# A change to a kernel

A Trainium2 kernel in raw Bass. Each change is traced through the code before it is run; then its result is given, and at the end why.

## The inputs

From the reference program:

~~~python
kernel_name = 'mk_vit_tower_cls_d1_tok_img256_84b0ac'
~~~

The reference program's inputs, by name, type and shape:

~~~text
x: float32 [16, 512, 512, 1]
cls_tok: float32 [1, 1, 256]
L0_tok_pos_emb: float32 [4096, 64]
L0_tok_dense_w: float32 [256, 256]
L0_tok_dense_b: float32 [256]
L0_attn_W_Q: float32 [256, 256]
L0_attn_W_K: float32 [256, 256]
L0_attn_W_V: float32 [256, 256]
L0_ffn_router_w: float32 [8, 256]
L0_ffn_w1: float32 [8, 256, 256]
L0_ffn_b1: float32 [8, 256]
L0_ffn_w2: float32 [8, 256, 256]
L0_ffn_b2: float32 [8, 256]
~~~

## The kernel

This version passes the check below. Parts that the changes do not touch are left out, as marked.

~~~python
from contextlib import ExitStack
import numpy as np
import concourse.bass as bass
from concourse import mybir
F32 = mybir.dt.float32
F32R = mybir.dt.float32r
U32 = mybir.dt.uint32
I32 = mybir.dt.int32
BF16 = mybir.dt.bfloat16
ALU = mybir.AluOpType
ACT = mybir.ActivationFunctionType
AX = mybir.AxisListType
P = 128
IMG, PATCH = 512, 16
B = 16
D = 256
KC = D // P
S = (IMG // PATCH) ** 2
TILES = 4
W = TILES * P
NJ = S // W
NB = B * NJ
E = 8
GAMMA = 0.96875
DECAY = GAMMA ** P
EPS = 1e-5
TOKENS = B * (S + 1)
REC = D + 16
AT_SHARE, AT_ROW = D, D + E
REGION = TOKENS + W
DUMMY = E
NX = (2 * TOKENS + E * (W - 1)) // W
STEPS = 4
NX = -(-NX // STEPS) * STEPS
# ... lines 35 to 43 stand in the diff
    with top:
        def sem(name):
            return top.enter_context(nc.semaphore(name))
        def wait(eng, s, value):
            if not isinstance(value, int) or value > 0:
                eng.wait_ge(s, value)
        def sb(name, shape, dt=F32):
            return top.enter_context(nc.sbuf_tensor(name, shape, dt))
        pair = [top.enter_context(nc.psum_tensor(f"pair{n}", [P, 2, 512], F32)) for n in range(4)]
# ... lines 53 to 58 stand in the diff
        cls_scattered, pads_stored = sem("cls_scattered"), sem("pads_stored")
        arrivals = [(s, SCATTERS * B) for s in scattered] + [(cls_scattered, 32), (pads_stored, PADS)]
# ... lines 61 to 72 stand in the diff
            return ctx.enter_context(nc.sbuf_tensor(name, shape, dt))
        mask_sb = sb("mask_sb", [P, P])
        iota_sb = sb("iota_sb", [P, E])
        before_sb = sb("before_sb", [P, 2, P])
        before_bf = sb("before_bf", [P, 2, P], BF16)
        rows_sb = sb("rows_sb", [P, NJ, TILES])
# ... lines 79 to 81 left out
        numbers_sb = sb("numbers_sb", [P, NX])
# ... lines 83 to 141 left out
        fuller = sb("fuller", [P, E, MOST])
        blocks_of = sb("blocks_of", [P, E])
        blocks_to = sb("blocks_to", [P, E])
        ones = sb("ones", [P, E])
        past, past_blocks = (buf[:, 0, :, :].rearrange("p a n -> p (a n)")[:, 0:NX * E]
                             .rearrange("p (x e) -> p x e", e=E) for buf in (by_cos, by_sin))
# ... lines 148 to 153 stand in the diff
        s0 = sb("s0", [P, 1])
        loaded = sem("loaded")
        x_loaded, x_hi_done, x_lo_done = sem("x_loaded"), sem("pixels_hi_done"), sem("pixels_lo_done")
        dense_split = sem("dense_split")
        half_set = sem("half_set")
        qkv_split = sem("qkv_split")
# ... lines 160 to 181 left out
        place_steps = sem("place_steps")
        row_done, begun, pad_done = sem("row_done"), sem("begun"), sem("pad_done")
        table = sem("table")
        raw_loaded = sem("raw_loaded")
        cls_mm, cls_qkv, cls_state = sem("cls_mm"), sem("cls_qkv"), sem("cls_state")
        cls_score, split_hi = sem("cls_score"), sem("split_hi")
# ... lines 188 to 194 stand in the diff
            return (j + d) % NJ
        def image(i, j, d):
            return i + (j + d) // NJ
        def lives(i, j, d):
            return not isinstance(i, int) or 0 <= NJ * i + j + d < NB
        def own(i, j, d=0):
            return NJ * i + j + d + 1
# ... lines 202 to 223 left out
        def _(sp):
            for dst, src in ((ident_sb[:, :], ident), (mask_sb[:, :], mask), (iota_sb[:, :], iota),
                             (h0[:, 0, 0, :], cls_rows), (router_sb[:, :, :], router_fm),
                             (dense_sb[:, :, :], dense_w.rearrange("(k p) n -> p k n", p=P)),
                             (bias_sb[:, :], dense_b), (pos_sb[:, :, :], pos_fm),
                             (qkv_sb[:, 0, :, :], wq.rearrange("(k p) n -> p k n", p=P)),
                             (qkv_sb[:, 1, :, :], wk.rearrange("(k p) n -> p k n", p=P)),
# ... lines 231 to 237 stand in the diff
                wait(sp, x_hi_done, own(i, j, -1))
                wait(sp, x_lo_done, own(i, j, -1))
                sp.dma_start(x_sb[:, :, :], x_fm[bass.ds(NJ * i + j, 1)].rearrange("a p k t -> (a p) k t"))\
                    .then_inc(x_loaded, 16)
            def store_r(i, j):
                sp.wait_ge(r_done, both(i, j))
                sp.dma_start(out[bass.ds(i * (S + 1) + 1 + j * W, W)].rearrange("(c p) n -> p c n", p=P),
# ... lines 245 to 251 left out
            for b in range(NX - MIN_X):
                sp.dma_start(records[E * REGION + b * W:E * REGION + (b + 1) * W].rearrange("(p c) n -> p c n", p=P),
                             pad[:, :, :]).then_inc(pads_stored, 16)
            sp.dma_start(out[TOKENS:TOKENS + W].rearrange("(p c) n -> p c n", p=P), pad[:, :, 0:D]).then_inc(pads_stored, 16)
            for e in range(E):
                for m, w in enumerate((w1, w2)):
                    sp.dma_start(raw[:, e, m, :, :], w[e].rearrange("(k p) n -> p k n", p=P)).then_inc(raw_loaded, 16)
# ... lines 259 to 265 left out
            for e in range(E):
                end = nc.values_load(end_of[0:1, e:e + 1], engines=[sp.engine], min_val=e * REGION,
                                     max_val=e * REGION + TOKENS)
                sp.dma_start(records[bass.ds(end, W)].rearrange("(p c) n -> p c n", p=P), pad[:, :, :])\
# ... lines 270 to 275 left out
        def _(pe):
            def split_product(dst, x, w, x_stationary):
                passes = [(k, a, b) for k in range(KC) for a, b in ((0, 1), (1, 0), (0, 0))]
                for n, (k, a, b) in enumerate(passes):
                    lhs, rhs = (x[a](k), w[b](k)) if x_stationary else (w[b](k), x[a](k))
                    mm = pe.matmul(dst, lhs, rhs, start=(n == 0), stop=(n == len(passes) - 1))
                return mm
            def half_bank(buf, c, width=D):
                return buf[:, c // 2, (c % 2) * D:(c % 2) * D + width]
            def transpose_tiles(src, dst, ready, base, tiles, done):
                for k in range(KC):
                    for c in range(tiles):
                        if k == 0:
                            pe.wait_ge(ready, base + c + 1)
                        mm = pe.transpose(dst[:, k, c * P:(c + 1) * P], src[:, c, k * P:(k + 1) * P], ident_sb[:, :])
                    mm.then_inc(done, 1)
            def project(i, j):
# ... lines 293 to 295 left out
                for c in range(TILES):
                    x = [lambda k, half=half: half[:, k, c * P:(c + 1) * P] for half in (x_hi, x_lo)]
                    w = [lambda k, half=half: half[:, k, :] for half in (dense_hi, dense_lo)]
                    mm = split_product(half_bank(pair[0], c), x, w, True)
                    if c % 2:
                        mm.then_inc(h0_mm, 1)
# ... lines 302 to 304 left out
            def qkv(i, j):
# ... lines 306 to 308 left out
                for m, dst, done in ((1, pair[1], k_mm), (0, pair[0], q_mm)):
# ... lines 310 to 314 left out
                    for f in range(KC):
                        w = [lambda k, half=half: half[:, m, k, f * P:(f + 1) * P] for half in (qkv_hi, qkv_lo)]
                        split_product(dst[:, f, :], x, w, False).then_inc(done, 1)
                wait(pe, z_done, states_through(i, j, -1))
                for c in range(TILES):
                    x = [lambda k, half=half: half[:, k, c * P:(c + 1) * P] for half in (a_hi, a_lo)]
                    w = [lambda k, half=half: half[:, 2, k, :] for half in (qkv_hi, qkv_lo)]
                    mm = split_product(half_bank(pair[2], c), x, w, True)
                    if c % 2:
                        mm.then_inc(v_mm, 1)
            def scores(i, j):
                pe.wait_ge(rope_done, 2 * own(i, j))
                for c in range(TILES):
                    for k in range(KC):
                        mm = pe.matmul(pair[1][:, 0, c * P:(c + 1) * P], k_sb[:, k, c * P:(c + 1) * P],
                                       q_sb[:, j, k, c * P:(c + 1) * P], start=(k == 0), stop=(k == KC - 1))
                mm.then_inc(s_mm, 1)
                pe.wait_ge(v_done, 2 * own(i, j))
                for c in range(TILES):
                    for k in range(KC):
                        mm = pe.transpose(pair[2][:, c // 2, (c % 2) * D + k * P:(c % 2) * D + (k + 1) * P],
                                          k_sb[:, k, c * P:(c + 1) * P], ident_sb[:, :])
                    if c % 2:
                        mm.then_inc(kt_mm, 1)
            def state_steps(i, j):
                pe.wait_ge(p_done, own(i, j))
                pe.wait_ge(placed, both(i, j, -2))
                for c in state_tiles(j):
                    if c % 2 == 0:
                        pe.wait_ge(kt_done, 2 * own(i, j, -1) + 1 + c // 2)
                    for k in range(KC):
                        mm = pe.matmul(pair[1 + c // 2][:, c % 2, k * D:(k + 1) * D],
                                       kt_sb[:, c, k * P:(k + 1) * P], v_sb[:, j, c, :], start=True, stop=True)
                    mm.then_inc(dz_mm, 1)
            def retention(i, j):
                pe.wait_ge(p_done, own(i, j))
                for c in range(TILES):
# ... lines 352 to 356 left out
                    mm = pe.matmul(half_bank(pair[3], c), p_sb[:, c, :], v_sb[:, j, c, :], start=False, stop=True)
                    if c % 2:
                        mm.then_inc(o_mm, 1)
# ... lines 360 to 366 left out
            def logits(src, tiles):
                for c in range(tiles):
                    for k in range(KC):
                        mm = pe.matmul(pair[0][:, 0, c * E:(c + 1) * E], src[:, k, c * P:(c + 1) * P],
                                       router_sb[:, k, :], start=(k == 0), stop=(k == KC - 1))
                mm.then_inc(lg_mm, 1)
            def ranks(parts):
                dst = pair[1][:, 1, 0:(TILES + 1) * E]
                pe.matmul(dst[:, 0:TILES * E], before_bf[0:parts, 0, :],
                          taken[0:parts, :, :].rearrange("p c e -> p (c e)"), start=True, stop=False)
                for c in range(TILES - 1):
                    later = TILES - 1 - c
                    pe.matmul(dst[:, (c + 1) * E:TILES * E].rearrange("p (c e) -> p c e", e=E),
                              before_bf[0:parts, 1, :], taken[0:parts, c:c + 1, :].to_broadcast([parts, later, E]),
                              start=False, stop=(c == TILES - 2))
                for c in range(TILES):
                    mm = pe.matmul(dst[:, TILES * E:], before_bf[0:parts, 1, :], taken[0:parts, c, :],
                                   start=(c == 0), stop=(c == TILES - 1))
                mm.then_inc(rank_mm, 1)
            pe.wait_ge(loaded, LOADS)
            for c in range(S // P):
                for k in range(KC):
                    mm = pe.matmul(half_bank(pair[c // TILES], c % TILES), pos_sb[:, k, c * P:(c + 1) * P],
                                   dense_sb[:, k, :], start=(k == 0), stop=(k == KC - 1))
            mm.then_inc(posw_mm, 1)
# ... lines 392 to 395 left out
            for m in range(3):
                x = [lambda k, half=half: half[:, k, 0:P] for half in (a_hi, a_lo)]
                w = [lambda k, half=half: half[:, m, k, :] for half in (qkv_hi, qkv_lo)]
                mm = split_product(half_bank(pair[2], m), x, w, True)
            mm.then_inc(cls_mm, 1)
            pe.wait_ge(cls_qkv, 3)
            for k in range(KC):
                mm = pe.matmul(pair[3][:, 0, k * D:(k + 1) * D], k0[0:1, k * P:(k + 1) * P], v0[0:1, :],
                               start=True, stop=True)
            mm.then_inc(cls_mm, 1)
# ... lines 406 to 444 left out
        def _(act):
            def copy_banks(dst, src, need, count, done):
                for m in range(2):
                    act.wait_ge(need, count + m + 1)
                    act.activation(dst(m), src[:, m, :], ACT.Copy).then_inc(done, 1)
            def high_x(i, j):
# ... lines 451 to 453 left out
                act.activation(x_hi[:, :, :], x_sb[:, :, :], ACT.Copy).then_inc(x_hi_done, 1)
# ... lines 455 to 472 left out
            act.wait_ge(loaded, LOADS)
            act.activation(dense_hi[:, :, :], dense_sb, ACT.Copy).then_inc(dense_split, 1)
            for m in range(2):
                act.wait_ge(at_mm, m + 1)
                act.activation(a_hi[:, m, 0:P], pair[3][:, m, 0:P], ACT.Copy).then_inc(a_hi_done, 1)
            act.wait_ge(cls_mm, 1)
            act.activation(q0, pair[2][:, 0, 0:D], ACT.Copy).then_inc(cls_qkv, 1)
            act.activation(k0, pair[2][:, 0, D:2 * D], ACT.Copy).then_inc(cls_qkv, 1)
            act.activation(v0, pair[2][:, 1, 0:D], ACT.Copy).then_inc(cls_qkv, 1)
            act.wait_ge(cls_mm, 2)
            act.activation(z_sb[:, 0, :, :].rearrange("p k n -> p (k n)"), pair[3][:, 0, :], ACT.Copy)\
                .then_inc(cls_state, 1)
            for m in range(2):
                act.wait_ge(nt_mm, m + 1)
                act.activation(nt_sb[:, 1, m, 0:P], pair[0][:, m, 0:P], ACT.Copy).then_inc(nt_done, 1)
# ... lines 488 to 505 left out
        def _(dve):
            def take_moments(which, src, tiles, turn_no):
                for c in range(tiles):
                    ins = dve.bn_stats(stats[which][:, c, :], src[:, c, :])
                ins.then_inc(stats_done[which], 1)
                wait_apart(dve, stats_done[which], turn_no + 1)
                for c in range(tiles):
                    ins = dve.bn_aggr(moments[which][:, c, :], stats[which][:, c, :])
                ins.then_inc(moments_done[which], 1)
            def norm(which, src, dst, tiles, turn_no, free):
# ... lines 516 to 518 left out
                for c in range(tiles):
                    dve.tensor_scalar(dst[:, c, :], src[:, c, :], moments[which][:, c, 0:1], rstd[which][:, c:c + 1],
                                      ALU.subtract, ALU.mult).then_inc(normed[which], 1)
            def two_tiles(buf, m):
                return buf[:, 2 * m:2 * m + 2, :].rearrange("p c n -> p (c n)")
            def add_position(i, j):
                wait(dve, h1_done, 2 * both(i, j, -2))
                for m in range(2):
                    dve.wait_ge(h0_mm, 2 * own(i, j, -1) + m + 1)
                    dve.tensor_tensor(two_tiles(h0[:, j, :, :], m), pair[0][:, m, :],
                                      two_tiles(posw, 2 * j + m), ALU.add).then_inc(h0_done, 1)
# ... lines 530 to 534 left out
            def low_a(i, j):
                wait(dve, v_mm, 2 * own(i, j, -1))
                for m in range(2):
                    dve.wait_ge(a_hi_done, 2 * both(i, j, -1) + m + 1)
                    dve.tensor_tensor(a_lo[:, m, :], pair[3][:, m, :], a_hi[:, m, :].bitcast(F32), ALU.subtract)\
                        .then_inc(a_lo_done, 1)
            def rotate(i, j, m):
                src, mm, tables = ((pair[1], k_mm, 2), (pair[0], q_mm, 0))[m]
                wait(dve, rope_done, 2 * own(i, j, -1) - 1 + m)
                dve.wait_ge(mm, 2 * own(i, j))
                for dst, table in ((by_cos, tables), (by_sin, tables + 1)):
                    ins = dve.tensor_tensor(dst[:, m, :, :], src[:, :, :],
                                            rope_sb[:, table, j:j + 1, :].to_broadcast([P, 2, W]), ALU.mult)
                ins.then_inc(rope_mult, 1)
            def masked(i, j):
                dve.wait_ge(s_mm, own(i, j))
                wait(dve, o_mm, 2 * own(i, j, -1))
                dve.tensor_tensor(p_sb[:, :, :], pair[1][:, 0, :].rearrange("p (c n) -> p c n", c=TILES),
                                  mask_sb[:, :].unsqueeze(1).to_broadcast([P, TILES, P]), ALU.mult)\
                    .then_inc(p_done, 1)
            def states(i, j, tiles):
                for c in tiles:
# ... lines 557 to 560 left out
                    dve.scalar_tensor_tensor(z_sb[:, n + 1, :, :].rearrange("p k n -> p (k n)"),
                                             z_sb[:, n, :, :].rearrange("p k n -> p (k n)"), DECAY,
                                             pair[1 + c // 2][:, c % 2, :], ALU.mult, ALU.add).then_inc(z_done, 1)
            def after_retention(i, j):
                dve.wait_ge(r_done, both(i, j, -1))
                for m in range(2):
                    dve.wait_ge(o_mm, 2 * own(i, j, -1) + m + 1)
                    dve.tensor_tensor(two_tiles(h1, m), pair[3][:, m, :], two_tiles(h0[:, j, :, :], m), ALU.add)\
# ... lines 569 to 582 left out
            def router(tiles, turn_no, j):
# ... lines 584 to 586 left out
                def step(ins):
                    ins.then_inc(route, 1)
                    landed[0] = landed[0] + 1
                def steps_landed():
                    dve.wait_ge(route, landed[0])
                wait_apart(dve, lg_done, turn_no + 1)
                for c in range(tiles):
                    ins = dve.max(top8[:, c, :], lg[:, c, :])
                ins.then_inc(top_done, 1)
                dve.wait_ge(top_done, turn_no + 1)
                dve.tensor_tensor(below[:, T, :], lg[:, T, :], top8[:, T, 0:1].to_broadcast(shape), ALU.subtract)\
                    .then_inc(below_done, 1)
                for c in range(tiles):
                    ins = dve.max_index(idx8[:, c, :], top8[:, c, :], lg[:, c, :])
                ins.then_inc(idx_done, 1)
                dve.wait_ge(idx_done, turn_no + 1)
                step(dve.tensor_copy(idxf[:, T, :], idx8[:, T, 0:2]))
                steps_landed()
                experts = iota_sb[:, :].unsqueeze(1).to_broadcast(shape)
                step(dve.tensor_tensor(hit0[:, T, :], experts, idxf[:, T, 0:1].to_broadcast(shape), ALU.is_equal))
                step(dve.tensor_tensor(hit1[:, T, :], experts, idxf[:, T, 1:2].to_broadcast(shape), ALU.is_equal))
                dve.wait_ge(expo_done, turn_no + 1)
                step(dve.tensor_reduce(zsum[:, T], expo[:, T, :], AX.X, ALU.add))
                steps_landed()
                step(dve.reciprocal(zrec[:, T], zsum[:, T]))
                step(dve.tensor_tensor(hits[:, T, :], hit0[:, T, :], hit1[:, T, :], ALU.add))
                steps_landed()
                wait(dve, rank_mm, turn_no)
                step(dve.tensor_copy(taken[:, T, :], hits[:, T, :]))
                step(dve.tensor_tensor(prob[:, T, :], expo[:, T, :], zrec[:, T].unsqueeze(2).to_broadcast(shape),
                                       ALU.mult))
                steps_landed()
                step(dve.tensor_tensor(picked[:, T, :], prob[:, T, :], hits[:, T, :], ALU.mult))
                steps_landed()
                step(dve.tensor_reduce(psum2[:, T], picked[:, T, :], AX.X, ALU.add))
                steps_landed()
                step(dve.tensor_scalar(psum2[:, T], psum2[:, T], 1e-12, None, ALU.max))
                steps_landed()
                step(dve.reciprocal(prec2[:, T], psum2[:, T]))
                steps_landed()
                step(dve.tensor_tensor(rec[:, j, T, AT_SHARE:AT_SHARE + E], picked[:, T, :],
                                       prec2[:, T].unsqueeze(2).to_broadcast(shape), ALU.mult))
            def places(turn_no, j, buffer_free):
# ... lines 630 to 632 left out
                dve.tensor_tensor(place[:, :, :], ranked[:, 0:TILES, :],
                                  free[:, :].unsqueeze(1).to_broadcast([P, TILES, E]), ALU.add)\
                    .then_inc(place_steps, 1)
                dve.wait_ge(place_steps, base + 1)
                dve.tensor_tensor(free[:, :], ranked[:, TILES, :], free[:, :], ALU.add).then_inc(placed, 1)
                for n, hit in enumerate((hit0, hit1)):
                    dve.tensor_tensor(mine[:, n, :, :], place[:, :, :], hit[:, :, :], ALU.mult)\
                        .then_inc(place_steps, 1)
                dve.wait_ge(place_steps, base + 3)
                dve.tensor_reduce(minef[:, :, :], mine[:, :, :, :], AX.X, ALU.add).then_inc(place_steps, 1)
# ... lines 643 to 645 left out
            def output_rows(i, j):
                dve.wait_ge(place_steps, PLACE * both(i, j, -1))
                dve.tensor_copy(rec[:, j, :, AT_ROW:AT_ROW + 1].bitcast(U32), rows_sb[:, j, :].unsqueeze(2))\
                    .then_inc(row_done, 1)
                dve.wait_ge(row_done, 2 * own(i, j, -1) + 1)
                dve.tensor_scalar(rows_sb[:, j, :], rows_sb[:, j, :], float(S + 1), None, ALU.add).then_inc(row_done, 1)
            dve.memset(half[:, :], -0.5).then_inc(half_set, 1)
            dve.wait_ge(loaded, LOADS)
# ... lines 654 to 656 left out
            dve.tensor_tensor(dense_lo[:, :, :], dense_sb, dense_hi[:, :, :].bitcast(F32), ALU.subtract)\
# ... lines 658 to 667 left out
            dve.tensor_copy(pad[:, :, AT_ROW:AT_ROW + 1].bitcast(U32),
                            pad_row_sb[:, :].unsqueeze(2)).then_inc(pad_done, 1)
# ... lines 670 to 672 left out
            for c in range(S // P):
                ins = dve.tensor_tensor(posw[:, c, :], pair[c // 4][:, (c // 2) % 2, (c % 2) * D:(c % 2) * D + D],
                                        bias_sb[:, :], ALU.add)
            ins.then_inc(posw_done, 1)
            for m in range(2):
                dve.wait_ge(a_hi_done, m + 1)
                dve.tensor_tensor(a_lo[:, m, 0:P], pair[3][:, m, 0:P], a_hi[:, m, 0:P].bitcast(F32), ALU.subtract)\
                    .then_inc(a_lo_done, 1)
            dve.wait_ge(cls_qkv, 3)
            dve.tensor_tensor(qk0, q0, k0, ALU.mult).then_inc(cls_score, 1)
            dve.wait_ge(cls_score, 1)
            dve.tensor_reduce(s0[:, :], qk0, AX.X, ALU.add).then_inc(cls_score, 1)
            dve.wait_ge(cls_score, 2)
            dve.scalar_tensor_tensor(h1[:, 0, :], v0, s0[:, 0:1], h0[:, 0, 0, :], ALU.mult, ALU.add)\
# ... lines 687 to 731 left out
            def step(ins):
                ins.then_inc(table, 1)
                made[0] += 1
            def steps_landed():
                dve.wait_ge(table, made[0])
            def by_expert(buf, n):
                return buf[:, :].unsqueeze(1).to_broadcast([P, n, E])
            dve.wait_ge(placed, NB + 1)
            dve.wait_ge(rope_done, 2 * NB)
            step(dve.tensor_tensor(count[:, :], free[:, :], starts_sb[:, :], ALU.subtract))
            step(dve.tensor_copy(end_of[:, :], free[:, :]))
            steps_landed()
            step(dve.tensor_tensor(fuller[:, :, :], count[:, :].unsqueeze(2).to_broadcast([P, E, MOST]),
                                   steps_sb[:, :].unsqueeze(1).to_broadcast([P, E, MOST]), ALU.is_gt))
            steps_landed()
            step(dve.tensor_reduce(blocks_of[:, :], fuller[:, :, :], AX.X, ALU.add))
            steps_landed()
            step(dve.tensor_tensor_scan(blocks_to[:, :], ones[:, :], blocks_of[:, :], 0.0, ALU.mult, ALU.add))
            steps_landed()
            step(dve.tensor_tensor(past[:, :, :], numbers_sb[:, :].unsqueeze(2).to_broadcast([P, NX, E]),
                                   by_expert(blocks_to, NX), ALU.is_ge))
            steps_landed()
            step(dve.tensor_reduce(expert_f[:, :], past[:, :, :], AX.X, ALU.add))
            step(dve.tensor_tensor(past_blocks[:, :, :], past[:, :, :], by_expert(blocks_of, NX), ALU.mult))
            steps_landed()
            step(dve.tensor_reduce(skipped[:, :], past_blocks[:, :, :], AX.X, ALU.add))
            steps_landed()
            step(dve.tensor_tensor(skipped[:, :], numbers_sb[:, :], skipped[:, :], ALU.subtract))
            steps_landed()
            step(dve.tensor_scalar(skipped[:, :], skipped[:, :], float(W), None, ALU.mult))
            steps_landed()
# ... lines 763 to 769 stand in the diff
        @block.gpsimd
        def _(pool):
            def inverse_deviation(which, tiles, turn_no):
                wait_apart(pool, moments_done[which], turn_no + 1)
                pool.tensor_scalar(var_eps[which][:, 0:tiles], moments[which][:, 0:tiles, 1], EPS, None, ALU.add)\
# ... lines 775 to 778 left out
            def low_x(i, j):
                pool.wait_ge(x_hi_done, own(i, j))
                wait(pool, h0_mm, 2 * own(i, j, -1))
                pool.tensor_tensor(x_lo[:, :, :], x_sb[:, :, :], x_hi[:, :, :].bitcast(F32), ALU.subtract)\
                    .then_inc(x_lo_done, 1)
            def rotate(i, j, m):
                if m == 1:
                    wait(pool, o_mm, 2 * own(i, j, -2))
                    dst = q_sb[:, j, :, :]
                else:
                    wait(pool, kt_mm, 2 * own(i, j, -1))
                    dst = k_sb[:, :, :]
                pool.wait_ge(rope_mult, 2 * own(i, j, -1) + m + 1)
                pool.tensor_tensor(dst[:, 0, :], by_cos[:, m, 0, :], by_sin[:, m, 1, :], ALU.subtract)
                pool.tensor_tensor(dst[:, 1, :], by_cos[:, m, 1, :], by_sin[:, m, 0, :], ALU.add)\
                    .then_inc(rope_done, 1)
            def residual(i, j):
# ... lines 796 to 799 left out
                pool.tensor_tensor(r_sb[:, j, :, :], h1[:, :, :], rec[:, j, :, 0:D], ALU.add).then_inc(r_done, 1)
            def scatter(i, j, tiles):
                wait_apart(pool, row_done, 2 * own(i, j, -1) + 1)
                for c in tiles:
                    for n in range(2):
                        pool.indirect_dma_start(records, bass.IndirectOffsetOnAxis(ap=place_of[:, j, n, c:c + 1], axis=0),
# ... lines 806 to 809 left out
            pool.wait_ge(loaded, LOADS)
            whole = "p m k n -> p (m k n)"
            pool.tensor_scalar(qkv_hi[:, :, :, :].rearrange(whole), qkv_sb[:, :, :, :].rearrange(whole), 1.0, 0.0,
                               ALU.mult, ALU.add).then_inc(split_hi, 1)
            pool.wait_ge(split_hi, 1)
            pool.tensor_tensor(qkv_lo[:, :, :, :].rearrange(whole), qkv_sb[:, :, :, :].rearrange(whole),
                               qkv_hi[:, :, :, :].rearrange(whole).bitcast(F32), ALU.subtract).then_inc(qkv_split, 1)
            inverse_deviation(1, 1, 0)
            pool.wait_ge(normed[1], 1)
            pool.tensor_tensor(r_sb[:, 1, 0, :], h1[:, 0, :], rec[:, 1, 0, 0:D], ALU.add).then_inc(r_done, 1)
            pool.wait_ge(place_steps, PLACE)
            for n in range(2):
                pool.indirect_dma_start(records, bass.IndirectOffsetOnAxis(ap=place_of[0:B, 1, n, 0:1], axis=0),
# ... lines 823 to 825 left out
            def turn(i, j):
# ... lines 827 to 835 left out
                if lives(i, j, -1):
                    residual(image(i, j, -1), parity(j, -1))
                if lives(i, j, -2):
                    scatter(image(i, j, -2), j, range(TILES // 2))
                if lives(i, j, 2):
# ... lines 841 to 847 stand in the diff
            return ctx.enter_context(nc.sbuf_tensor(name, shape, dt))
# ... lines 849 to 882 stand in the diff
            half = m * SIDE + KC * D
            eng.wait_ge(w_hi_done, n + 1)
            return eng.tensor_tensor(every[:, e, half:half + KC * D], raw[:, e, m, :, :].rearrange("p k n -> p (k n)"),
                                     every[:, e, m * SIDE:half].bitcast(F32), ALU.subtract)
        def own(i, j, d=0):
            return STEPS * i + j + d + 1
        def lives(i, j, d):
            return not isinstance(i, int) or 0 <= STEPS * i + j + d < NX
        def at(i, j, d):
            return i + (j + d) // STEPS, (j + d) % STEPS
        def schedule(eng, turn):
            for j in range(STEPS):
                turn(0, j)
            with eng.Fori(1, NX // STEPS - 1) as i:
                for j in range(STEPS):
                    turn(i, j)
            for j in range(STEPS):
                turn(NX // STEPS - 1, j)
        block = ctx.enter_context(nc.Block())
        @block.sync
        def _(sp):
            def load(i, j):
                wait(sp, t_mm, 2 * own(i, j, -STEPS))
                wait(sp, share_here, own(i, j, -STEPS))
                first = nc.values_load(record_of[0:1, bass.ds(STEPS * i + j, 1)], engines=[sp.engine], min_val=0,
# ... lines 908 to 915 stand in the diff
            for j in range(STEPS):
                load(0, j)
            def turn(i, j):
                if lives(i, j, STEPS):
                    load(*at(i, j, STEPS))
            schedule(sp, turn)
            for j in range(STEPS):
                sp.wait_ge(added[j], ADDS * (NX // STEPS))
        @block.tensor
        def _(pe):
            def transposes(i, j):
# ... lines 927 to 929 left out
                for k in range(KC):
                    for c in range(TILES):
                        mm = pe.transpose(pair[0][:, k, c * P:(c + 1) * P], x_in[:, j, c, k * P:(k + 1) * P],
                                          ident_sb[:, :])
                    mm.then_inc(t_mm, 1)
            def first(i, j):
# ... lines 936 to 941 left out
                for f in range(KC):
                    n = 0
                    for k in range(KC):
                        for h, x in ((1, x_hi), (0, x_lo), (0, x_hi)):
                            mm = pe.matmul(pair[1 + 2 * o][:, f, :], w[:, h, k, f * P:(f + 1) * P], x[:, k, :],
                                           start=(n == 0), stop=(n == 3 * KC - 1))
                            n += 1
                    mm.then_inc(h_mm, 1)
            def second(i, j):
                o = j % 2
# ... lines 952 to 968 stand in the diff
            pe.wait_ge(w_lo_done, 2 * E - POOLS)
# ... lines 970 to 977 stand in the diff
                if lives(i, j, 2):
                    transposes(*at(i, j, 2))
                second(i, j)
            schedule(pe, turn)
        @block.scalar
        def _(act):
            def high_x(i, j):
                for k in range(KC):
                    wait(act, h_mm, 2 * own(i, j, -1))
                    act.wait_ge(t_mm, 2 * own(i, j, -1) + k + 1)
                    act.activation(x_hi[:, k, :], pair[0][:, k, :], ACT.Copy).then_inc(x_hi_done, 1)
# ... lines 989 to 993 left out
                    act.wait_ge(h_mm, 2 * own(i, j, -1) + f + 1)
                    act.activation(g[:, o, f, :], pair[1 + 2 * o][:, f, :], ACT.Gelu, bias=bias[:, o, f:f + 1])\
                        .then_inc(gelu_done, 1)
            def high_g(i, j):
                o = j % 2
# ... lines 999 to 1010 stand in the diff
            high_g(0, 0)
            def turn(i, j):
                if lives(i, j, 1):
# ... lines 1014 to 1022 stand in the diff
                return nc.values_load(expert_of[0:1, bass.ds(STEPS * i + j, 1)], engines=[dve.engine], min_val=0,
                                      max_val=E - 1)
            def low_x(i, j):
                for k in range(KC):
                    dve.wait_ge(x_hi_done, 2 * own(i, j, -1) + k + 1)
                    dve.tensor_tensor(x_lo[:, k, :], pair[0][:, k, :], x_hi[:, k, :].bitcast(F32), ALU.subtract)\
                        .then_inc(x_lo_done, 1)
            def take_w1(i, j):
                e = expert(i, j)
                wait(dve, gelu_done, 2 * own(i, j, -2))
                dve.sem_inc(apart, 1)
                dve.tensor_copy(w1_sb[:, j % 2, :], every[:, bass.ds(e, 1), 0:SIDE].rearrange("p a n -> p (a n)"))
                dve.tensor_copy(bias[:, j % 2, :], b1_sb[:, bass.ds(e, 1), :].rearrange("p a n -> p (a n)"))\
# ... lines 1036 to 1044 stand in the diff
                o = j % 2
# ... lines 1046 to 1093 stand in the diff
                        out, bass.IndirectOffsetOnAxis(ap=row_of[:, j, c:c + 1], axis=0),
                        y_sb[:, j % 2, c, :], None, compute_op=ALU.add).then_inc(added[j], 16)
# ... lines 1096 to 1102 stand in the diff
def _tables():
    inv_freq = (np.float32(1.0) / np.float32(10000.0) ** (np.arange(0, D, 2, dtype=np.float32) / np.float32(D)))
    angle = (inv_freq[:, None] * np.arange(1, S + 1, dtype=np.float32)[None, :]).astype(np.float64)
    at = np.arange(S) % P
    grow, fall = GAMMA ** (at + 1.0), GAMMA ** (P - 1.0 - at)
    rope = np.stack([np.cos(angle) * grow, np.sin(angle) * grow, np.cos(angle) * fall, np.sin(angle) * fall], axis=1)
    j, i = np.arange(P)[:, None], np.arange(P)[None, :]
    mask = np.where(j <= i, GAMMA ** -float(P), 0.0)
    t = np.arange(P)
    f32 = np.float32
    return {
        "rope": rope.reshape(P, 4, NJ, W).astype(np.float32),
        "mask": mask.astype(np.float32),
        "ident": np.eye(P, dtype=np.float32),
        "iota": np.broadcast_to(np.arange(E, dtype=np.float32), (P, E)),
        "before": np.stack([t[:, None] < t[None, :], np.ones((P, P))], axis=1).astype(f32),
        "rows": (1 + np.arange(NJ)[:, None] * W + np.arange(TILES)[None, :] * P + t[:, None, None]).astype(f32),
        "cls_row": ((t % B) * (S + 1)).astype(f32)[:, None],
        "pad_row": (TOKENS + np.arange(W).reshape(P, TILES)).astype(f32),
# ... lines 1122 to 1128 stand in the diff
    import concourse.bacc as _bacc
    from concourse import mybir as _mybir
    from concourse.bass_utils import run_bass_kernel_spmd as _run
    a = {k: _np.asarray(v) for k, v in inputs.items()}
    halves = _np.concatenate([_np.arange(0, D, 2), _np.arange(1, D, 2)])
    x = _patches(a["x"].reshape(B, IMG, IMG)).reshape(B, KC, P, NJ, W).transpose(0, 3, 2, 1, 4).reshape(NB, P, KC, W)
    g = IMG // 8
    pos = a["L0_tok_pos_emb"].reshape(g, g, 8, 8).transpose(0, 2, 1, 3).reshape(1, IMG, IMG)
    given = {
# ... lines 1138 to 1140 left out
        "dense_b": _np.broadcast_to(a["L0_tok_dense_b"], (P, D)),
        "cls_rows": _np.broadcast_to(a["cls_tok"].reshape(1, D), (P, D)),
        "wq": a["L0_attn_W_Q"][:, halves],
        "wk": a["L0_attn_W_K"][:, halves],
        "wv": a["L0_attn_W_V"],
        "router_fm": a["L0_ffn_router_w"].T.reshape(KC, P, E).transpose(1, 0, 2),
# ... lines 1147 to 1153 stand in the diff
    arrays, args = {}, {}
    for name in _INS:
        v = _np.ascontiguousarray(given[name])
        arrays[name] = v
        args[name] = nc.dram_tensor(name, v.shape, _mybir.dt.from_np(v.dtype), kind="ExternalInput").ap()
    out = nc.dram_tensor("out", (TOKENS + W, D), _mybir.dt.float32, kind="ExternalOutput").ap()
# ... lines 1160 to 1162 left out
~~~

## The check

Each version is built for the chip and then run in the instruction-level simulator with its race detector on. The run must end, and the outputs must be finite and agree with the reference within bounds. A version can fail by a data race, a semaphore race, a deadlock, NaN or inf, wrong values, a read of memory that it has not written, or a refusal by the build. The simulator fills memory that was never written with NaN and refuses most reads of bytes that still belong to an earlier tile.

## Change 1, to the kernel above

~~~diff
--- before.py
+++ after.py
@@ -35,9 +35,10 @@
 MIN_X = -(-2 * TOKENS // W)
 MOST = -(-TOKENS // W)
 SCATTERS = 16 * 2 * TILES
+ADDS = 16 * TILES
 PADS = 16 * (NX - MIN_X + 1 + E)
 def vit_kernel(nc, x_fm, pos_fm, dense_w, dense_b, cls_rows, wq, wk, wv, router_fm, w1, b1_fm, w2, b2,
-               rope, mask, ident, iota, before, rows, cls_row, pad_row, starts, steps, numbers, hi_lo, out):
+               rope, mask, ident, iota, before, rows, cls_row, pad_row, starts, steps, numbers, adds_before, out):
     assert NX - MOST > 0
     records = nc.dram_tensor("records", [E * REGION + NX * W, REC], F32, kind="Internal").ap()
     top = ExitStack()
@@ -53,6 +54,7 @@
         raw = sb("raw", [P, E, 2, KC, D])
         expert_of = sb("expert_of", [P, NX], I32)
         record_of = sb("record_of", [P, NX], I32)
+        adds_due = sb("adds_due", [P, NX], I32)
         pad = sb("pad", [P, TILES, REC])
         ident_sb = sb("ident_sb", [P, P])
         scattered = [sem(f"scattered{j}") for j in range(NJ)]
@@ -61,12 +63,12 @@
         phase1(nc, sem, wait, pair, raw, expert_of, record_of, pad, ident_sb, scattered, cls_scattered, pads_stored,
                records, x_fm, pos_fm, dense_w, dense_b, cls_rows,
                wq, wk, wv, router_fm, w1, w2, rope, mask, ident, iota, before, rows, cls_row, pad_row, starts, steps,
-               numbers, out)
-        phase2(nc, sem, wait, pair, raw, expert_of, record_of, ident_sb, arrivals, records, b1_fm, b2, hi_lo, out)
+               numbers, adds_before, adds_due, out)
+        phase2(nc, sem, wait, pair, raw, expert_of, record_of, adds_due, ident_sb, arrivals, records, b1_fm, b2, out)
 def phase1(nc, sem, wait, pair, raw, expert_of, record_of, pad, ident_sb, scattered, cls_scattered, pads_stored,
            records, x_fm, pos_fm, dense_w, dense_b, cls_rows,
            wq, wk, wv, router_fm, w1, w2, rope, mask, ident, iota, before, rows, cls_row, pad_row, starts, steps,
-           numbers, out):
+           numbers, adds_before, adds_due, out):
     ctx = ExitStack()
     with ctx:
         def sb(name, shape, dt=F32):
@@ -148,6 +150,9 @@
         expert_f = sb("expert_f", [P, NX])
         skipped = sb("skipped", [P, NX])
         real_expert = sb("real_expert", [P, NX])
+        stays = sb("stays", [P, NX])
+        has_round = sb("has_round", [P, NX])
+        adds_before_sb = sb("adds_before_sb", [P, NX])
         record_f = sb("record_f", [P, NX])
         end_of = sb("end_of", [P, E], I32)
         q0, k0, v0, qk0 = (by_sin[:, 0, n // 2, n % 2 * D:(n % 2 + 1) * D] for n in range(4))
@@ -188,7 +193,7 @@
         r_stored = [sem(f"r_stored{j}") for j in range(NJ)]
         cls_stored = sem("cls_stored")
         apart = sem("apart")
-        LOADS = 20 * 16
+        LOADS = 21 * 16
         ROUTE = 13
         PLACE = 5
         def parity(j, d):
@@ -231,7 +236,7 @@
                              (qkv_sb[:, 2, :, :], wv.rearrange("(k p) n -> p k n", p=P)),
                              (before_sb[:, :, :], before), (rows_sb[:, :, :], rows), (cls_row_sb[:, :], cls_row),
                              (pad_row_sb[:, :], pad_row), (steps_sb[:, :], steps), (numbers_sb[:, :], numbers),
-                             (starts_sb[:, :], starts),
+                             (starts_sb[:, :], starts), (adds_before_sb[:, :], adds_before),
                              (rope_sb[:, 0:2, :, :], rope[:, 0:2]), (rope_sb[:, 2:4, :, :], rope[:, 2:4])):
                 sp.dma_start(dst, src).then_inc(loaded, 16)
             def load_x(i, j):
@@ -763,7 +768,18 @@
             step(dve.scalar_tensor_tensor(record_f[:, :], expert_f[:, :], float(REGION), skipped[:, :], ALU.mult,
                                           ALU.add))
             step(dve.tensor_scalar(real_expert[:, :], expert_f[:, :], float(E - 1), None, ALU.min))
-            steps_landed()
+            step(dve.tensor_tensor(stays[:, 1:], expert_f[:, 1:], expert_f[:, :NX - 1], ALU.is_equal))
+            step(dve.tensor_scalar(has_round[:, :], adds_before_sb[:, :], float(ADDS), None, ALU.is_gt))
+            steps_landed()
+            step(dve.tensor_tensor(past[:, :, 0], real_expert[:, :], expert_f[:, :], ALU.is_equal))
+            step(dve.tensor_tensor(stays[:, 1:], stays[:, 1:], has_round[:, 1:], ALU.mult))
+            steps_landed()
+            step(dve.tensor_tensor(stays[:, 1:], stays[:, 1:], past[:, 1:, 0], ALU.mult))
+            steps_landed()
+            step(dve.scalar_tensor_tensor(stays[:, 1:], stays[:, 1:], -float(ADDS), adds_before_sb[:, 1:], ALU.mult,
+                                          ALU.add))
+            steps_landed()
+            step(dve.tensor_copy(adds_due[:, 1:], stays[:, 1:]))
             step(dve.tensor_copy(record_of[:, :], record_f[:, :]))
             step(dve.tensor_copy(expert_of[:, :], real_expert[:, :]))
             steps_landed()
@@ -841,7 +857,8 @@
                     low_x(image(i, j, 2), j)
             schedule(pool, turn)
             scatter(B - 1, NJ - 1, range(TILES // 2, TILES))
-def phase2(nc, sem, wait, pair, raw, expert_of, record_of, ident_sb, arrivals, records, b1_fm, b2, hi_lo, out):
+def phase2(nc, sem, wait, pair, raw, expert_of, record_of, adds_due, ident_sb, arrivals, records, b1_fm,
+           b2, out):
     ctx = ExitStack()
     with ctx:
         def sb(name, shape, dt=F32):
@@ -849,34 +866,29 @@
         SIDE = 2 * KC * D
         every = sb("every", [P, E, 2 * SIDE], F32R)
         b1_sb = sb("b1_sb", [P, E, KC])
-        b2_sb = sb("b2_sb", [2, E, D])
-        b2_hi = sb("b2_hi", [2, E, D], F32R)
-        b2_part = sb("b2_part", [2, E, D])
-        b2_rows = sb("b2_rows", [2, E, D], F32R)
-        hi_lo_sb = sb("hi_lo_sb", [2, 2])
-        ones_row = sb("ones_row", [2, P], F32R)
+        b2_sb = sb("b2_sb", [P, E, D])
         w1_sb = sb("w1_sb", [P, 2, SIDE], F32R)
         bias = sb("bias", [P, 2, KC])
-        share = sb("share", [P, 2, TILES])
+        out_bias = sb("out_bias", [P, STEPS, D])
+        share = sb("share", [P, STEPS, TILES])
         row_of = sb("row_of", [P, STEPS, TILES], U32)
         x_in = sb("x_in", [P, STEPS, TILES, REC])
         x_hi = sb("x_hi", [P, KC, W], F32R)
         x_lo = sb("x_lo", [P, KC, W], F32R)
         g = raw[:, 0:2, :, :, :].rearrange("p o k a n -> p o k (a n)")
         y_sb = raw[:, 2:4, :, :, :].rearrange("p o m k n -> p o (m k) n")
+        y_full = sb("y_full", [P, TILES, D])
         g_hi = sb("g_hi", [P, 2, KC, W], F32R)
         g_lo = sb("g_lo", [P, 2, KC, W], F32R)
         apart = sem("apart_p2")
-        small_in, w_hi_done, b2_steps = sem("small_in"), sem("w_hi_done"), sem("b2_steps")
+        small_in, w_hi_done = sem("small_in"), sem("w_hi_done")
         w_lo_done, w_lo_pool = sem("w_lo_done"), sem("w_lo_pool")
-        ones_set = sem("ones_set")
         x_loaded = [sem(f"records_in{n}") for n in range(STEPS)]
         t_mm, x_hi_done, x_lo_done = sem("t_mm"), sem("x_hi_done"), sem("x_lo_done")
         w1_here, share_here = sem("w1_here"), sem("share_here")
         h_mm, gelu_done, g_hi_done, g_lo_done = sem("h_mm"), sem("gelu_done"), sem("g_hi_done"), sem("g_lo_done")
-        y_mm, y_done = sem("y_mm"), sem("y_done")
+        y_mm, y_full_done, y_done = sem("y_mm"), sem("y_full_done"), sem("y_done")
         added = [sem(f"added{n}") for n in range(STEPS)]
-        ADDS = 16 * TILES
         POOLS = 5
         def w_lo(eng, n):
             e, m = n // 2, n % 2
@@ -908,8 +920,7 @@
                                        max_val=E * REGION + (NX - 1) * W)
                 sp.dma_start(x_in[:, j, :, :], records[bass.ds(first, W)].rearrange("(p c) n -> p c n", p=P))\
                     .then_inc(x_loaded[j], 16)
-            for dst, src in ((b2_sb[0:1, :, :], b2.unsqueeze(0)), (b2_sb[1:2, :, :], b2.unsqueeze(0)),
-                             (hi_lo_sb[:, :], hi_lo), (b1_sb[:, :, :], b1_fm)):
+            for dst, src in ((b2_sb[:, :, :], b2), (b1_sb[:, :, :], b1_fm)):
                 sp.dma_start(dst, src).then_inc(small_in, 16)
             for s, count in arrivals:
                 sp.wait_ge(s, count)
@@ -952,17 +963,15 @@
                 e = nc.values_load(expert_of[0:1, bass.ds(STEPS * i + j, 1)], engines=[pe.engine], min_val=0,
                                    max_val=E - 1)
                 pe.wait_ge(g_lo_done, own(i, j))
-                wait(pe, y_done, own(i, j, -1))
+                wait(pe, y_full_done, own(i, j, -1))
                 for c in range(TILES):
                     dst = pair[2][:, c // 2, (c % 2) * D:(c % 2) * D + D]
-                    pe.matmul(dst, ones_row[:, :], b2_rows[:, bass.ds(e, 1), :].rearrange("p a n -> p (a n)"),
-                              start=True, stop=False)
                     n = 0
                     for k in range(KC):
                         for x, h in ((g_hi, 1), (g_lo, 0), (g_hi, 0)):
                             part = SIDE + (h * KC + k) * D
                             w = every[:, bass.ds(e, 1), part:part + D].rearrange("p a n -> p (a n)")
-                            mm = pe.matmul(dst, x[:, o, k, c * P:(c + 1) * P], w, start=False, stop=(n == 3 * KC - 1))
+                            mm = pe.matmul(dst, x[:, o, k, c * P:(c + 1) * P], w, start=(n == 0), stop=(n == 3 * KC - 1))
                             n += 1
                 mm.then_inc(y_mm, 1)
             transposes(0, 0)
@@ -970,8 +979,6 @@
             pe.wait_ge(w_lo_pool, POOLS)
             first(0, 0)
             transposes(0, 1)
-            pe.wait_ge(b2_steps, 3)
-            pe.wait_ge(ones_set, 1)
             def turn(i, j):
                 if lives(i, j, 1):
                     first(*at(i, j, 1))
@@ -999,12 +1006,18 @@
                 wait(act, y_mm, own(i, j, -2))
                 act.wait_ge(gelu_done, 2 * own(i, j))
                 act.activation(g_hi[:, o, :, :], g[:, o, :, :], ACT.Copy).then_inc(g_hi_done, 1)
+            def weigh(i, j):
+                act.wait_ge(share_here, own(i, j))
+                act.wait_ge(y_full_done, own(i, j))
+                ii, jj = at(i, j, -2)
+                wait(act, added[jj], ADDS * (ii + 1))
+                for c in range(TILES):
+                    ins = act.activation(y_sb[:, j % 2, c, :], y_full[:, c, :], ACT.Copy, scale=share[:, j, c:c + 1])
+                ins.then_inc(y_done, 1)
             for e in range(E):
                 for m in range(2):
                     act.activation(every[:, e, m * SIDE:m * SIDE + KC * D],
                                    raw[:, e, m, :, :].rearrange("p k n -> p (k n)"), ACT.Copy).then_inc(w_hi_done, 1)
-            act.wait_ge(small_in, 16 * 4)
-            act.activation(b2_hi[:, :, :], b2_sb[:, :, :], ACT.Copy).then_inc(b2_steps, 1)
             high_x(0, 0)
             gelu(0, 0)
             high_x(0, 1)
@@ -1014,9 +1027,12 @@
                     gelu(*at(i, j, 1))
                 if lives(i, j, 2):
                     high_x(*at(i, j, 2))
+                if lives(i, j, -1):
+                    weigh(*at(i, j, -1))
                 if lives(i, j, 1):
                     high_g(*at(i, j, 1))
             schedule(act, turn)
+            weigh(NX // STEPS - 1, STEPS - 1)
         @block.vector
         def _(dve):
             def expert(i, j):
@@ -1036,9 +1052,11 @@
                     .then_inc(w1_here, 1)
             def take_share(i, j):
                 e = expert(i, j)
-                wait(dve, y_done, own(i, j, -2))
+                wait(dve, y_done, own(i, j, -STEPS))
+                wait(dve, added[j], ADDS * i)
                 dve.sem_inc(apart, 1)
-                dve.tensor_copy(share[:, j % 2, :].unsqueeze(2), x_in[:, j, :, bass.ds(AT_SHARE + e, 1)])
+                dve.tensor_copy(out_bias[:, j, :], b2_sb[:, bass.ds(e, 1), :].rearrange("p a n -> p (a n)"))
+                dve.tensor_copy(share[:, j, :].unsqueeze(2), x_in[:, j, :, bass.ds(AT_SHARE + e, 1)])
                 dve.tensor_copy(row_of[:, j, :].unsqueeze(2), x_in[:, j, :, AT_ROW:AT_ROW + 1].bitcast(U32))\
                     .then_inc(share_here, 1)
             def low_g(i, j):
@@ -1046,48 +1064,44 @@
                 dve.wait_ge(g_hi_done, own(i, j))
                 dve.tensor_tensor(g_lo[:, o, :, :], g[:, o, :, :], g_hi[:, o, :, :].bitcast(F32), ALU.subtract)\
                     .then_inc(g_lo_done, 1)
-            def weigh(i, j):
+            def add_b2(i, j):
                 dve.wait_ge(share_here, own(i, j))
                 dve.wait_ge(y_mm, own(i, j))
-                ii, jj = at(i, j, -2)
-                wait(dve, added[jj], ADDS * (ii + 1))
-                for c in range(TILES):
-                    ins = dve.tensor_scalar(y_sb[:, j % 2, c, :], pair[2][:, c // 2, (c % 2) * D:(c % 2) * D + D],
-                                            share[:, j % 2, c:c + 1], None, ALU.mult)
-                ins.then_inc(y_done, 1)
-            dve.memset(ones_row[:, :].bitcast(F32), 1.0).then_inc(ones_set, 1)
+                wait(dve, y_done, own(i, j, -1))
+                dve.tensor_tensor(y_full[:, :, :], pair[2][:, :, :].rearrange("p b (c n) -> p (b c) n", n=D),
+                                  out_bias[:, j:j + 1, :].to_broadcast([P, TILES, D]), ALU.add)\
+                    .then_inc(y_full_done, 1)
             for n in range(POOLS, 2 * E):
                 w_lo(dve, n).then_inc(w_lo_done, 1)
             low_x(0, 0)
-            dve.wait_ge(small_in, 16 * 4)
+            dve.wait_ge(small_in, 16 * 2)
             dve.wait_ge(w_lo_done, 2 * E - POOLS)
             dve.wait_ge(w_lo_pool, POOLS)
             take_w1(0, 0)
             take_share(0, 0)
-            dve.tensor_scalar(b2_part[:, :, :], b2_sb[:, :, :], hi_lo_sb[:, 0:1], None, ALU.mult).then_inc(b2_steps, 1)
-            dve.wait_ge(b2_steps, 2)
-            dve.scalar_tensor_tensor(b2_rows[:, :, :], b2_hi[:, :, :].bitcast(F32), hi_lo_sb[:, 1:2], b2_part[:, :, :],
-                                     ALU.mult, ALU.add).then_inc(b2_steps, 1)
             take_w1(0, 1)
             low_x(0, 1)
-            low_g(0, 0)
             def turn(i, j):
+                if lives(i, j, -1):
+                    add_b2(*at(i, j, -1))
+                low_g(i, j)
                 if lives(i, j, 2):
                     take_w1(*at(i, j, 2))
                     low_x(*at(i, j, 2))
                 if lives(i, j, 1):
                     take_share(*at(i, j, 1))
-                    low_g(*at(i, j, 1))
-                weigh(i, j)
             schedule(dve, turn)
+            add_b2(NX // STEPS - 1, STEPS - 1)
         @block.gpsimd
         def _(pool):
             for n in range(POOLS):
                 w_lo(pool, n).then_inc(w_lo_pool, 1)
             def turn(i, j):
                 pool.wait_ge(y_done, own(i, j))
-                ii, jj = at(i, j, -1)
-                wait(pool, added[jj], ADDS * (ii + 1))
+                if lives(i, j, -1):
+                    due = nc.values_load(adds_due[0:1, bass.ds(STEPS * i + j, 1)], engines=[pool.engine], min_val=1,
+                                         max_val=ADDS * (NX // STEPS))
+                    pool.wait_ge(added[(j - 1) % STEPS], due)
                 pool.sem_inc(apart, 1)
                 for c in range(TILES):
                     pool.indirect_dma_start(
@@ -1096,7 +1110,7 @@
             schedule(pool, turn)
 _INS = ("x_fm", "pos_fm", "dense_w", "dense_b", "cls_rows", "wq", "wk", "wv", "router_fm", "w1", "b1_fm", "w2",
         "b2", "rope", "mask", "ident", "iota", "before", "rows", "cls_row", "pad_row", "starts", "steps", "numbers",
-        "hi_lo")
+        "adds_before")
 def _patches(img):
     n, g = img.shape[0], IMG // PATCH
     return img.reshape(n, g, PATCH, g, PATCH).transpose(0, 2, 4, 1, 3).reshape(n, D, S)
@@ -1122,7 +1136,7 @@
         "starts": np.broadcast_to(np.arange(E, dtype=f32) * REGION, (P, E)),
         "steps": np.broadcast_to(np.arange(MOST, dtype=f32) * W, (P, MOST)),
         "numbers": np.broadcast_to(np.arange(NX, dtype=f32), (P, NX)),
-        "hi_lo": np.array([[0, 1], [1, -1]], f32),
+        "adds_before": np.broadcast_to(((np.arange(NX) - 1) // STEPS + 1).astype(f32) * ADDS, (P, NX)),
     }
 def kernel(**inputs):
     import numpy as _np
@@ -1147,7 +1161,7 @@
         "w1": a["L0_ffn_w1"],
         "b1_fm": a["L0_ffn_b1"].reshape(E, KC, P).transpose(2, 0, 1),
         "w2": a["L0_ffn_w2"],
-        "b2": a["L0_ffn_b2"],
+        "b2": _np.broadcast_to(a["L0_ffn_b2"], (P, E, D)),
         **_tables(),
     }
     nc = _bacc.Bacc("TRN2", target_bir_lowering=False, num_devices=1)
~~~

### Trace

1. Hunks in order.
- Constants: `ADDS = 64` moves to module level, and the parameter `hi_lo` becomes `adds_before`.
- Outer level: `adds_due` [P, 72] int32 (288 bytes) is shared by both phases.
- Phase 1: `stays`, `has_round` and `adds_before_sb` are new, 288 bytes each. One more load is issued and `LOADS` is 21*16.
- Router tail: new DVE steps fill `adds_due[:, 1:]`.
- Phase 2 buffers: the split b2 rows go away. `b2_sb` [P,E,D], `out_bias`, four-deep `share`, `y_full` and `y_full_done` arrive.
- `small_in` now has two loads. PE drops the bias matmul and waits for `y_full_done`.
- ACT gains `weigh`. DVE gains `add_b2` and moves `low_g`.
- Pool waits for a loaded value `due`. The host supplies the tables.

2. Sizes. TOKENS = 16*1025 = 16400, so NX = (32800 + 4088)//512 = 72, already a multiple of 4, giving 18 rounds. Phase 2 per partition: outer raw 32768, three tables 864, pad 4352, ident 512, together 38496. Phase tensors: every 65536, b1 64, b2 8192, w1 8192, bias 16, out_bias 4096, share 64, row_of 64, x_in 17408, x_hi and x_lo 8192, y_full 4096, g_hi and g_lo 16384, together 132304. The total 170800 is far below 208 KiB. Phase 1 grows by 1152 bytes, and its total cannot be formed because lines 83 to 141 are left out.

3. Load count. The list holds ident, mask, iota, cls_rows, router, dense, bias, pos, wq, wk, wv (11), before, rows, cls_row (14), pad_row, steps, numbers, starts (18), adds_before (19), and two rope halves (21). This matches `21 * 16`. For `small_in`, b2 and b1 give 32 and DVE waits for `16 * 2`. The ACT wait left together with `b2_hi`. ACT's `bias` comes from `take_w1`, after DVE's wait.

4. Table arithmetic. `adds_before[x] = ((x-1)//4+1)*64`: x=1..4 gives 64, x=5 gives 128, x=71 gives 18*64 = 1152, which equals `max_val`. `has_round` is `> 64`, so x=1..4 never subtract. At x=5, `due` is 64 or 128, so `min_val=1` holds. Column 0 is never written. Is it read? Pool turn (0,0) fails `lives(i, j, -1)`, and the Fori begins at i=1, so no.

5. DVE dependences in that tail. `stays` reads `expert_f`, landed earlier. `past[:, :, 0]` is overwritten after `past_blocks` and `expert_f` have landed, and it reads `real_expert` after the added `steps_landed()`. Each in-place multiply is followed by a landing. The int copy reads a landed `stays`, and the final `steps_landed()` covers it. Every step increments `table` and `made[0]` together.

6. Does the reduced wait leave two adds on one row of `out` in flight? For block x of the same real expert as x-1, `due` asks only for block x-5. A token appears at most once per expert, since its two choices are distinct indices, so x and x-1 name different token rows. Pads carry rows TOKENS+0..511 and within an expert's region occur only from its end, so at most its last block holds them, and they are distinct inside it. The blocks beyond the last expert have `expert_f` = 8 and `real_expert` = 7, so the `is_equal` factor is 0 and the wait is full.

7. Follow x-1, x (same expert), x+1 (next expert). Pool at x+1 waits in full only for x. What covers x-1? `weigh(x+1)` on ACT waits `added[jj]` at distance -2, exactly block x-1, before writing `y_sb`, and Pool waits `y_done` of x+1. So at the issue of x+1 everything through x-1 has landed. By induction only the immediate predecessor can be in flight.

8. Is the semaphore count ambiguous? `added[(j-1)%4]` receives 64 from x-5 and 64 from x-1. The Trainium skill's DMA page warns that two DMAs in flight on one semaphore can fill each other's count. Here x-1 issues only after `weigh(x-1)` saw x-3, whose own `weigh` saw x-5, so the count of x-5 is complete before x-1 adds anything. The low `due` is already met when waited for. The full `due` needs all four DMAs of x-1. `take_share` for block b waits `ADDS*i`, the total through b-4, before b's adds are possible. No foreign increment can meet it.

9. Would a checker see all indirect adds to `out` as overlapping? The four adds of one block are issued with nothing between them, on one target. The new pair x-1, x is the same kind with disjoint rows. The Trainium skill does say an accumulate beside another access of the same bytes loses data; step 6 keeps the bytes distinct.

10. Buffers.
- `y_full`: `add_b2(b)` waits `y_done >= b`, so `weigh(b-1)` has read it. `weigh(b)` waits `y_full_done >= b+1`.
- pair[2]: `second(b)` waits `y_full_done >= b`, so `add_b2(b-1)` has read both banks. `y_mm >= b+1` guards the read. The view `p b (c n) -> p (b c) n` has steps 512 and 256 and merges.
- `share[j]` and `out_bias[j]`: rewritten after `y_done >= b-3`, meaning `weigh(b-4)` finished. `row_of[j]` is rewritten after `added[j] >= 64*i`.
- `y_sb` overlays `raw[:, 2:4]`: `weigh(0)` follows `add_b2(0)`, which follows DVE's `w_lo_done` and `w_lo_pool` waits. ACT's own reads of raw are covered by the same chain, since `w_lo` waits for `w_hi_done`.

11. First matmul `start=(n == 0)` in each half bank: the first half is finished when the second half clears the bank's bits, so no sum is cut. The six passes otherwise stand.

12. Deadlock, turn x.
- PE: first(x+1), transposes(x+2), second(x).
- ACT: gelu(x+1), high_x(x+2), weigh(x-1), high_g(x+1).
- DVE: add_b2(x-1), low_g(x), take_w1(x+2), low_x(x+2), take_share(x+1).

add_b2(x-1) needs y_mm of PE turn x-1 and weigh(x-2) of ACT turn x-1. low_g(x) needs high_g(x) of ACT turn x-1. second(x) needs both. high_x(x+2) needs the PE's early part of turn x. weigh(x-1) needs add_b2(x-1) and the adds of x-3. Pool x-3 needs only older items. No arrow returns. At x=0, `low_g(0)` uses the prologue's `high_g(0, 0)`. At the end, ACT's and DVE's trailing calls supply block 71, which SP and Pool wait for.

13. Does moving `low_g` break its buffer? `g_hi_done` of b implies `y_mm >= b-1`, so block b-2's `g_lo` has been read. `gelu(x+1)` overwrites `g` of x-1, read by low_g(x-1) one DVE turn before. The guard line of `gelu` is left out, but a wait for g_lo of x-1 would be satisfiable.

14. Legality. DVE `add_b2` has one PSUM and one SBUF input. ACT Copy takes a [P,1] fp32 pointer scale, which the Trainium skill's ScalarE page allows as a per-partition operand. Pool's register-valued `wait_ge` has the same form as `own(i, j)` inside Fori.

15. Weighing. No fault was found. The riskiest access is the add of x+1 against x-1 after a reduced wait, closed by `wait(act, added[jj], ADDS * (ii + 1))` in `weigh`. What remains open is the unseen phase 1 space total and the treatment of disjoint indirect adds. The forecast is that the version passes.

Verdict before the run: it passes the check (chance of passing: 82 in 100).

### Result

The version passed the check.

## Why change 1 passed

A near version failed with a semaphore race:

~~~text
SemaphoreRace: Pool (I-6640) waits for semaphore $190 added0 >= 1, which can be met by Pool (I-6618) (incremented it to 16) and also by Pool (I-6627) (incremented it to 64): on hardware the wait may pass after either.
~~~

From that version to this one:

~~~diff
--- before.py
+++ after.py
@@ -152,5 +152,5 @@
         real_expert = sb("real_expert", [P, NX])
         stays = sb("stays", [P, NX])
-        added_less = sb("added_less", [P, NX])
+        has_round = sb("has_round", [P, NX])
         adds_before_sb = sb("adds_before_sb", [P, NX])
         record_f = sb("record_f", [P, NX])
@@ -770,12 +770,13 @@
             step(dve.tensor_scalar(real_expert[:, :], expert_f[:, :], float(E - 1), None, ALU.min))
             step(dve.tensor_tensor(stays[:, 1:], expert_f[:, 1:], expert_f[:, :NX - 1], ALU.is_equal))
-            step(dve.tensor_scalar(added_less[:, :], adds_before_sb[:, :], 1.0, None, ALU.subtract))
+            step(dve.tensor_scalar(has_round[:, :], adds_before_sb[:, :], float(ADDS), None, ALU.is_gt))
             steps_landed()
             step(dve.tensor_tensor(past[:, :, 0], real_expert[:, :], expert_f[:, :], ALU.is_equal))
-            step(dve.tensor_tensor(stays[:, 1:], stays[:, 1:], added_less[:, 1:], ALU.mult))
+            step(dve.tensor_tensor(stays[:, 1:], stays[:, 1:], has_round[:, 1:], ALU.mult))
             steps_landed()
             step(dve.tensor_tensor(stays[:, 1:], stays[:, 1:], past[:, 1:, 0], ALU.mult))
             steps_landed()
-            step(dve.tensor_tensor(stays[:, 1:], adds_before_sb[:, 1:], stays[:, 1:], ALU.subtract))
+            step(dve.scalar_tensor_tensor(stays[:, 1:], stays[:, 1:], -float(ADDS), adds_before_sb[:, 1:], ALU.mult,
+                                          ALU.add))
             steps_landed()
             step(dve.tensor_copy(adds_due[:, 1:], stays[:, 1:]))
~~~

The place most easily broken is Pool's wait `pool.wait_ge(added[(j - 1) % STEPS], due)`, whose value is computed on DVE.

In the near version a block with `stays` = 1 gets `adds_before - (adds_before - 1)` = 1. Block 0's four adds raise `added0` by 16 each, so a wait for 1 can be met after any of them. The message names I-6618 (to 16) and I-6627 (to 64), likely the first and fourth adds of block 0. The rule behind the message: a wait that is not already met by increments waited for before must not be satisfiable also by an increment that is ordered neither after the wait nor after the increments it counted.

This version subtracts only a whole round: `-float(ADDS)` times `stays`. It also masks the first round with `has_round`, `adds_before > 64`. Blocks 1 to 4 therefore wait for the full 64. From block 5 on, a reduced wait asks for the previous round's total, a multiple of 64.

That total is complete before block x-1 adds anything, because `wait(act, added[jj], ADDS * (ii + 1))` makes `weigh(x-1)` see x-3 and `weigh(x-3)` see x-5. The same wait in `weigh(x+1)` covers x-1 before x+1 is issued.

The one pair left in flight belongs to one real expert. The `is_equal` factors ensure that, so the token rows differ, and the pad rows lie only in the expert's last block.

The trace in hindsight. The forecast was right. Steps 4, 6, 7 and 8 decided it: the first round waits in full, rows are distinct within one expert, every reduced due value is a multiple of 64, and the -2 wait in `weigh` makes that total already complete. Step 2 left the phase 1 total open and step 9 left open how disjoint indirect adds are treated; the pass settles both for the build and the simulator, and nothing for a chip. Step 13 rested on the left-out guard of `gelu`, as it said.

To carry over. When a DMA semaphore wait is relaxed through a computed value, check that each value is a full-block total already complete, or already waited for, before the next block can increment that semaphore, the first round included, and that the accesses left in flight touch distinct rows.
